# A change to a kernel

A Trainium2 kernel in raw Bass. Each change is traced through the code before it is run; then its result is given, and at the end why.

## The inputs

The reference program's inputs, by name, type and shape:

~~~text
L0_attn_x: float32 [4, 1024, 128]
L0_attn_Wqkv: float32 [8, 24]
L0_attn_bqkv: float32 [24]
L0_attn_Wr: float32 [128, 128]
L0_attn_br: float32 [128]
L0_ffn_in_proj_w: float32 [384, 128]
L0_ffn_in_proj_b: float32 [384]
L0_ffn_out_proj_w: float32 [128, 128]
L0_ffn_out_proj_b: float32 [128]
L0_ffn_gate_w: float32 [8, 128]
L0_ffn_gate_b: float32 [8]
L0_ffn_expert_w: float32 [8, 128, 128]
L0_ffn_expert_b: float32 [8, 128]
L0_ffn_ln1_w: float32 [128]
L0_ffn_ln1_b: float32 [128]
L0_ffn_ln2_w: float32 [128]
L0_ffn_ln2_b: float32 [128]
~~~

## The kernel

This version passes the check below. Parts that the changes do not touch are left out, as marked.

~~~python
from contextlib import ExitStack
import concourse.bass as bass
from concourse import mybir
B, S, D, H = 4, 1024, 128, 16
HE = D // H
NE = 8
P = 128
T = S // P
HALF = 512
TH = HALF // P
HG = 4
NG = H // HG
# ... lines 13 to 28 left out
NSLOT = len(SLOTS)
# ... lines 30 to 33 left out
SETS = [sets_of(qh) for qh in range(2)]
def is_half(qh, s):
    return sum(w for _kt, _c, _q0, w in SETS[qh][s]) < HALF
# ... lines 37 to 50 left out
UNIT = [(k, k * NPASS + i, qh, hg, n) for k in range(NSLOT) for i, (qh, hg) in enumerate(PASSES)
        for n in range(len(UNITS[qh]))]
NU = len(UNIT)
NP = NSLOT * NPASS
PASS_FIRST = [next(n for n, u in enumerate(UNIT) if u[1] == gp) for gp in range(NP)] + [NU]
GROUP_FIRST = [0]
# ... lines 57 to 59 left out
UNITS_OF = [[] for _ in range(GROUP_FIRST[-1])]
# ... lines 61 to 65 left out
FIRST_UNIT = [u[0] for u in UNITS_OF]
SETS_ALL = len(UNITS_OF)
PAIRS = 3
def pair(g, i):
    return (2 * g + i) % PAIRS
NPB = 8
LAG = 3
RING = 3
LEAD = 10
NVB = 4
V_OF = [k % NVB for k in range(NSLOT)]
LAST_HALF = (1, B - 1, 1)
# ... lines 78 to 88 stand in the diff
              "rope0": ("DVE", 1.9, 0.1), "rope1": ("DVE", 1.1, 0.1), "keep": ("SP", 1.0, 2.5), "sq": ("POOL", 3.3, 0.2),
              "roots": ("ACT", 0.4, 1.6), "centre": ("DVE", 1.5, 0.1), "scale": ("DVE", 1.6, 0.1), "exp": ("ACT", 0.3, 0.2),
              "pick0": ("DVE", 1.3, 0.1), "pick1": ("DVE", 1.4, 0.1), "pick2": ("DVE", 1.4, 0.1), "pick3": ("DVE", 1.0, 0.1),
# ... lines 92 to 97 stand in the diff
    if x[2] in PIECES:
        n, pe, _free, dve = JOB_TIMES[x[2]]
        return n * pe + (n - 1) * 0.8 + 0.3 + dve
# ... lines 101 to 108 left out
def all_turns():
    out, ends = {}, {}
    def p1(b):
        def x(name, j, b_=b):
            return ("p1", b_, name, j)
# ... lines 114 to 129 left out
        def x(name, n=0):
            b_, j_ = before_half(b, j, n)
            return (work, b_, name, j_)
# ... lines 133 to 149 left out
    def p2(b, j):
        def x(name, n=0):
            b_, j_ = before_half(b, j, n)
            return ("p2", b_, name, j_)
# ... lines 154 to 180 left out
    def p3(b, j):
        def x(name, n=0):
            b_, j_ = before_half(b, j, n)
            return ("p3", b_, name, j_)
        def last(name, n):
            b_, j_ = before_half(b, j, n)
            return ("p3", b_, name, TH * j_ + TH - 1)
        k = slot_of(1, b)
# ... lines 189 to 199 stand in the diff
        out[x("pick0")] = [x("exp"), last("e1", 2)]
        for c in range(1, 4):
# ... lines 202 to 208 stand in the diff
            out[("p3", b, "e1", t)] = [("p3", b, "e0", t), ("p3", *((b, "moe", t - 2) if t >= 2 else (b - 1, "moe", T + t - 2)))]
            out[("p3", b, "moe", t)] = [("p3", b, "e1", t), x("bias")]
        out[x("stats2")] = [last("moe", 0)]
# ... lines 212 to 229 left out
BEFORE_TURNS = ([("p1", 0, "stats", 0), ("p1", 0, "root", 0), ("p1", 0, "stats", 1), ("p1", 0, "root", 1), ("p0", 0, "pairs", 0),
                 ("p1", 0, "rows", 0), ("p1", 0, "xT", 0), ("p0", 0, "bound", 0), ("p1", 0, "rows", 1), ("p0", 0, "roots", 0),
                 ("p1", 0, "q", 0), ("p1", 0, "k", 0), ("p1", 0, "parts_out", 0), ("p1", 0, "xT", 1), ("p1", 0, "v", 0),
# ... lines 233 to 239 stand in the diff
    done = {("p1", 0, "load", j): 0.0 for j in range(2)}
    for x in BEFORE_TURNS + list(done):
        waits.pop(x, None)
        done[x] = 0.0
    latest = {}
    followers = {x: [y for y in waits if x in waits[y]] for x in waits}
    def late(x):
        if x not in latest:
            latest[x] = min([ends[x] * UNIT_TIME if x in ends else 1e9] + [late(y) for y in followers[x]]) - takes(x) - (2.0 if x[2] in PIECES else 1.0)
        return latest[x]
    for x in reversed(list(waits)):
        late(x)
    pending = sorted(waits, key=late)
    clock = {"PE": 0.0, "ACT": 0.0, "DVE": 0.0, "POOL": 0.0, "SP": 0.0}
# ... lines 254 to 262 stand in the diff
        if x[2] == "q" and len(uses) >= 2:
            u = uses[-2]
            if done.get((u[0], u[1], "parts_out", u[3]), 1e9) > t or (u[0] == "p2" and done.get((u[0], u[1], "sq", u[3]), 1e9) > t):
                return False
        if x[2] == "v":
            k = slot_of(0 if x[0] == "p1" else 1, x[1])
            if k >= NVB and p < 2 * ((k - NVB + 1) * GB + LAG):
                return False
        return True
    def operands(x, t):
        if x[2] in ("e0", "e1"):
            if (x[1], x[3] // TH) != LAST_HALF[1:]:
                return ready(x, t, NPOINT)
            before = [y for y in waits[x] if y[2] in ("e0", "e1")] + [(*x[0:2], "bias", (x[3] - 2) // TH)]
# ... lines 277 to 300 left out
    def finish(x):
        _n, _pe, free, dve = JOB_TIMES[x[2]]
# ... lines 303 to 305 left out
        done[x] = begin + dve + 0.1
    for p in range(NPOINT):
        g = p // 2
        units = UNITS_OF[g]
        at_point.append([])
        if p % 2 == 0:
            if units[0] % UB == 0:
# ... lines 313 to 334 stand in the diff
        if room and open_job:
            x, c = open_job
# ... lines 337 to 345 stand in the diff
        others(t, p, True)
    for gp in range(NP):
        done.setdefault(("evacuated", gp), clock["PE"] + 3.0)
# ... lines 349 to 356 left out
    pending.sort(key=left, reverse=True)
    first = len(jobs)
    while pending or begun:
# ... lines 360 to 369 left out
        if clock["DVE"] <= t:
            x = next((x for x in pending if x[2] not in PIECES and turn_time(x)[0] == "DVE" and ready(x, t, NPOINT)), None)
            if begun and begun[0][1] <= t and ready(begun[0][0], t, NPOINT) and (x is None or left(begun[0][0]) > left(x)):
                x, _end = begun.pop(0)
# ... lines 374 to 382 stand in the diff
                clock["DVE"] = t1 + dve
                done[x] = t1 + dve + 0.1
# ... lines 385 to 390 left out
        assert t < 1200, (t, begun, pending[:3])
    before = [(*x, c, c == PIECES.get(x[2], 1) - 1) for x in BEFORE_TURNS for c in range(PIECES.get(x[2], 1))]
# ... lines 393 to 399 stand in the diff
assert [x[:4] for x in TURNS if x[2] in PIECES] == JOBS
PLACE = {x[:4]: -1 for x in BEFORE}
PLACE.update({x[:4]: p for p in range(NPOINT) for x in DURING[p]})
# ... lines 403 to 414 left out
def done(job):
    return JOB[job] + 1
# ... lines 417 to 424 left out
def build(nc, x_d, wqkv_d, bqk_d, bv_d, wr_d, br_d, win_d, binqk_d, binv_d, wo_d, bo_d, wg_d, bg_d, we_d, be_d,
          l1w_d, l1b_d, l2w_d, l2b_d, cos_d, sin_d, pairs_d, ident_d, seen_d, later_d, headsum_d, iota8_d, pick_rows_d, count_d, out_d):
    ctx = ExitStack()
    with ctx:
        def sb(name, shape, dt=F32):
            return ctx.enter_context(nc.sbuf_tensor(name, shape, dt))
        def sem(name):
            return ctx.enter_context(nc.semaphore(name))
# ... lines 433 to 439 left out
        x2_d = dram("x2", [B, 2, P, TH, D])
        xn_d = dram("xn", [B, 2, P, TH, D])
        ident = sb("ident", [P, P])
# ... lines 443 to 459 left out
        we = sb("we", [P, NE * D])
        be = sb("be", [NE, D])
        l1w = sb("l1w", [P, D])
        l1b = sb("l1b", [P, D])
        l2w = sb("l2w", [P, D])
        l2b = sb("l2b", [P, D])
# ... lines 466 to 471 left out
        probs = [sb(f"probs{i}", [P, 2, HALF]) for i in range(NPB)]
        num = [sb(f"num{i}", [P, HALF]) for i in range(2)]
# ... lines 474 to 477 left out
        shift = sb("shift", [P, NSLOT])
# ... lines 479 to 483 left out
        xT = [sb(f"xT{a}", [P, 2, HALF]) for a in range(2)]
# ... lines 485 to 493 left out
        tops = sb("tops", [P, 3])
# ... lines 495 to 503 left out
        xrow0 = sb("xrow0", [P, T, D])
        xrow = sb("xrow", [P, T, D])
# ... lines 506 to 519 left out
        attT = [sb(f"attT{a}", [P, TH, P]) for a in range(2)]
        xr3 = sb("xr3", [P, TH, D])
        x2r = sb("x2r", [P, TH, D])
        y = sb("y", [P, 2, TH, D])
        x1 = sb("x1", [P, TH, D])
        x1T = [sb(f"x1T{i}", [P, TH, P]) for i in range(2)]
# ... lines 526 to 531 left out
        G = [sb(f"G{i}", [P, TH, NE]) for i in range(2)]
        GT = sb("GT", [NE, TH, P])
        x1b = [sb(f"x1b{i}", [P, TH, D]) for i in range(2)]
        prod = sb("prod", [P, 2, NE // 2, D])
# ... lines 536 to 541 stand in the diff
        first_weights_in = sem("first_weights_in")
        bv_in = sem("bv_in")
# ... lines 544 to 551 left out
        side_done = sem("side_done")
        side_free = sem("side_free")
# ... lines 554 to 559 left out
        rows_ready = [sem(f"rows_ready{i}") for i in range(3)]
# ... lines 561 to 569 left out
        probs_raw = sem("probs_raw")
        probs_masked = sem("probs_masked")
        group_done = sem("group_done")
# ... lines 573 to 586 left out
        num_out = [sem(f"num_out{i}") for i in range(2)]
# ... lines 588 to 591 left out
        rden_in = [sem(f"rden_in{a}") for a in range(2)]
        att_ready = [sem(f"att_ready{a}") for a in range(2)]
# ... lines 594 to 604 stand in the diff
        y_out = [sem(f"y_out{j}") for j in range(2)]
        NARROW = [(headsum[:, :], xrow[:, 0, 0:H], headsum_d), (pick_rows[:, :, :], xrow[:, TH:T, :], pick_rows_d)]
# ... lines 607 to 626 left out
        def bank_of(job):
            i = JOB_BANK[JOB[job]]
# ... lines 629 to 634 stand in the diff
            engine.wait_ge(side_free, done((("p1", "p2")[a], b, "k", j)))
            use = part_count(a, b, j)
# ... lines 637 to 641 left out
        def _(sp):
            def bc(ap):
                return ap.unsqueeze(0).broadcast_to([P, ap.shape[0]])
            def rows_of(dst, b, j):
                return dst[b].rearrange("(t p) d -> p t d", p=P)[:, TH * j:TH * j + TH, :]
# ... lines 647 to 671 left out
            def exact(k):
# ... lines 673 to 690 left out
                if a == 0:
                    if k:
                        sp.wait_ge(group_done, GROUP_OF[k * UB + 1 - NPB] + 1)
                    for i in range(2):
                        rows = mrow_d[k, i].rearrange("g h s -> (g h) s")
# ... lines 696 to 713 left out
            def sums(a, b, name, i):
# ... lines 715 to 720 left out
                if name == "nat_in":
# ... lines 722 to 726 left out
                    rows = num_d[k, i].rearrange("g h v s -> (g h) v s")
# ... lines 728 to 735 left out
            def turn(work, b, name, i):
# ... lines 737 to 743 left out
                if work == "p2" and name == "load":
                    if b:
                        sp.wait_ge(rows_out, 32 * (2 * (b - 1) + i + 1))
                    else:
                        sp.wait_ge(narrowed, n_narrow)
                    sp.dma_start(xrow[:, TH * i:TH * i + TH, :], rows_of(x_d, b, i)).then_inc(x_in[1][i], 16)
                if name == "keep":
                    sp.wait_ge(xn_ready, 2 * b + i + 1)
                    sp.dma_start(x2_d[b, i], xrow[:, TH * i:TH * i + TH, :]).then_inc(rows_out, 16)
                    sp.dma_start(xn_d[b, i], xn[:, :, :]).then_inc(rows_out, 16)
                if work == "p3" and name == "load":
                    n = 2 * b + i
                    sp.wait_ge(rows_out, 32 * (n + 1))
                    if n:
                        b0, j0 = before_half(b, i)
                        sp.wait_ge(side_free, done(("p3", b0, "out", j0)))
# ... lines 760 to 771 stand in the diff
                sp.dma_start(t[:], d).then_inc(first_weights_in, 16)
            sp.dma_start(bv[:, :], bc(bv_d)).then_inc(bv_in, 16)
# ... lines 774 to 782 left out
            for gp in range(2, NP):
                first = max(PASS_FIRST[gp] - LEAD, PASS_FIRST[gp - RING + 1] if gp >= RING else 0)
                if gp % NPASS == 2:
                    first = max(first, PASS_FIRST[gp - 2])
# ... lines 787 to 802 left out
            for j in range(2):
                sp.wait_ge(y_out[j], 16 * B)
        @block.tensor
        def _(pe):
# ... lines 807 to 810 left out
            def start_job(job):
                if FREE_AT[JOB[job]]:
                    pe.wait_ge(side_free, FREE_AT[JOB[job]])
# ... lines 814 to 821 stand in the diff
            def project(a, b, w, name, j, c, last):
                job = ("p1" if a == 0 else "p2", b, name, j)
                work = job[0]
                if name in ("xT", "rT"):
                    out = start_job(job)
                    src = (xrow0[:, TH * j:TH * j + TH, :] if a == 0 else xn if name == "xT" else rope)
                    pe.wait_ge(xn_ready if a and name == "xT" else rows_ready[a], 2 * b + j + 1)
                    for t in range(TH):
                        ins = pe.transpose(out[:, t * P:(t + 1) * P], src[:, t, :], ident[:, :])
                    ins.then_inc(side_done, 1)
                if name in ("q", "k"):
# ... lines 833 to 845 stand in the diff
                if name == "norm":
                    out = start_job(job)
# ... lines 848 to 853 left out
                    ins.then_inc(side_done, 1)
                if name == "top":
# ... lines 856 to 859 left out
                    ins.then_inc(side_done, 1)
# ... lines 861 to 866 left out
                if name == "shift":
                    out = start_job(job)
                    pe.wait_ge(gap_ready, b + 1)
                    pe.matmul(out[:, 0:1], ones[0:1, :], sh1[:, :], start=True, stop=True).then_inc(side_done, 1)
            def combine(a, b, w, name, i, c, last):
                work = "p2" if a == 0 else "p3"
                job = (work, b, name, i)
                if name == "num":
# ... lines 875 to 879 left out
                    ins.then_inc(side_done, 1)
                if name == "att_turned":
# ... lines 882 to 885 left out
                    ins.then_inc(side_done, 1)
                if name == "out":
                    out = bank_of(job) if c else start_job(job)
                    if not c and (a, b, i) == LAST_HALF:
# ... lines 890 to 896 stand in the diff
                if name not in PIECES:
                    return
                job = (work, b, name, i)
                if name == "pairs":
                    out = start_job(job)
                    pe.matmul(out[0:VC, 0:VC], pairs[:, 0, :], pairs[:, 1, :], start=True, stop=True).then_inc(side_done, 1)
                if name == "bound":
                    out = start_job(job)
                    pe.wait_ge(first_total, 1)
                    pe.matmul(out[:, 0:1], ones[0:VC, :], total[:, :], start=True, stop=True).then_inc(side_done, 1)
                if work == "p1":
                    if name == "suffix":
                        out = bank_of(job) if c else start_job(job)
                        if (b, i, c) == (0, 1, 0):
                            pe.wait_ge(weights_in, 16 * n_weights)
# ... lines 912 to 918 stand in the diff
                        project(0, b, wqkv, name, i, c, last)
                if work == "p2":
# ... lines 921 to 924 left out
                if work == "p3":
                    if name in ("num", "att_turned", "out"):
                        combine(1, b, wo, name, i, c, last)
                    if name == "x1T":
# ... lines 929 to 935 stand in the diff
                        job_read((work, b, "x1T", i))
                        for t in range(TH):
                            ins = pe.matmul(out[:, t * NE:(t + 1) * NE], x1T[i][:, t, :], wg[:, :], start=True, stop=True)
                        ins.then_inc(side_done, 1)
                    if name == "GT":
                        out = start_job(job)
                        pe.wait_ge(G_ready, 2 * b + i + 1)
                        for t in range(TH):
                            ins = pe.transpose(out[0:NE, t * P:(t + 1) * P], G[i][:, t, :], ident[:, :])
                        ins.then_inc(side_done, 1)
                    if name == "bias":
# ... lines 947 to 960 stand in the diff
                s = UNITS[qh][i][0]
                u = gp % RING
                if s == 0:
                    pe.wait_ge(qs_in[u], landed(gp))
                if g == 0:
                    pe.wait_ge(side_free, N_SCORES)
                else:
                    pe.wait_ge(probs_raw, FIRST_UNIT[g - 1] + 1)
# ... lines 969 to 978 left out
            def value_group(g):
# ... lines 980 to 991 left out
                last = s == len(SETS[qh]) - 1
# ... lines 993 to 1044 left out
            def tail():
# ... lines 1046 to 1066 left out
        def _(act):
            def evacuate(gp):
                act.wait_ge(group_done, GROUP_FIRST[gp + 1])
                if gp >= 2:
# ... lines 1071 to 1074 left out
                    else:
                        act.wait_ge(num_out[gp % 2], stored_num(gp - 2))
                act.activation(num[gp % 2][:, :], acc[:, :], ACT.Copy).then_inc(acc_read, 1)
            step = [0]
            def link(ins):
                step[0] += 1
                ins.then_inc(act_step, 1)
                act.wait_ge(act_step, step[0])
            def turn(work, b, name, i):
                if (work, b, name, i) in K_BY_ACT:
                    act.wait_ge(side_done, done((work, b, name, i)))
                    act.activation(part[part_count(0, b, i) % 2][:, 1, 0, :], bank_of((work, b, name, i)), ACT.Identity, bias=bqk[:, 1:2]).then_inc(act_parts, 1)
                if (work, b, name, i) == ("p1", 0, "parts_out", 0):
                    k_out(act, 0, b, i)
                if work == "p0" and name == "roots":
                    act.wait_ge(first_square, 1)
                    link(act.activation(clw[:, :], c2w[:, :], ACT.Ln))
                    act.activation(ccw[:, :], clw[:, :], ACT.Exp, scale=0.5).then_inc(first_root, 1)
                if work == "p2" and name == "roots":
                    act.wait_ge(square_ready, b + 1)
                    link(act.activation(cl[:, :], c2[:, :], ACT.Ln))
# ... lines 1096 to 1109 stand in the diff
            act.preload_act_table_set("natural_log_exp_and_others")
            for _t, landing, d in NARROW:
                act.dma_start(landing, d).then_inc(narrow_in, 16)
            act.wait_ge(narrow_in, 16 * n_narrow)
            for t, landing, _d in NARROW:
                act.activation(t, landing, ACT.Copy).then_inc(narrowed, 1)
            for t, d in BROADCAST:
                act.dma_start(t[:, :], d.unsqueeze(0).broadcast_to([P, d.shape[0]])).then_inc(weights_in, 16)
# ... lines 1118 to 1123 left out
            for n in range(NU):
# ... lines 1125 to 1134 left out
                if len(UNITS_OF[g]) == 1:
                    low_, high = sorted((pair(g, 0), pair(g, 1)))
                    src = scores[:, low_:high + 1:high - low_, :, 0:HALF // 2]
                    dst = probs[n % NPB][:, :, :].rearrange("p a (c s) -> p a c s", c=2)
                else:
                    src = scores[:, pair(g, n - FIRST_UNIT[g]), :, :].rearrange("p c s -> p (c s)")
                    dst = probs[n % NPB][:, :, :].rearrange("p c s -> p (c s)")
# ... lines 1142 to 1155 left out
        def _(pool):
# ... lines 1157 to 1161 left out
            def link(ins):
                step[0] += 1
                ins.then_inc(pool_step, 1)
                pool.wait_ge(pool_step, step[0])
            def root(w, n, ts):
# ... lines 1167 to 1170 left out
            def squares(a, b, j):
                pool.wait_ge(side_free, done(("p2", b, "k", j)))
                if 2 * b + j:
                    pool.wait_ge(side_done, done(("p2", b if j else b - 1, "norm", 1 - j)))
# ... lines 1175 to 1177 left out
            def turn(work, b, name, i):
# ... lines 1179 to 1184 left out
                if work == "p3":
# ... lines 1186 to 1188 left out
                        root(3, 2 * b + i, slice(0, TH))
                    if name == "moe":
                        pool.wait_ge(products_ready, b * T + i + 1)
# ... lines 1192 to 1198 stand in the diff
                if not diag:
                    return
                a = SLOTS[k][0]
                buf = probs[n % NPB]
                pool.wait_ge(probs_raw, n + 1)
# ... lines 1204 to 1228 left out
        def _(dve):
            step = [0]
            def link(ins):
                step[0] += 1
                ins.then_inc(dve_step, 1)
                dve.wait_ge(dve_step, step[0])
            def written(job):
                dve.wait_ge(side_done, done(job))
                return bank_of(job)
            def freeing(ins):
# ... lines 1239 to 1244 stand in the diff
                return row[:, :].unsqueeze(1).broadcast_to([P, n, row.shape[1]])
            def moments(w, src, j):
                for t in range(TH):
                    ins = dve.bn_stats(stats[w][:, TH * j + t, :], src[:, t, :])
                link(ins)
                for t in range(TH):
                    ins = dve.bn_aggr(mv[w][:, TH * j + t, :], stats[w][:, TH * j + t, :])
                ins.then_inc(var_ready[w], 1)
            def normalised(dst, src, w, t, c):
                return dve.tensor_scalar(dst, src, mv[w][:, t, 0:1], rstd[w][:, c:c + 1], ALU.subtract, ALU.mult)
            def centred_with(w, dst, weight):
                for t in range(TH):
                    ins = dve.scalar_tensor_tensor(out=dst[:, t, :], in0=dst[:, t, :], scalar=mv[w][:, t, 0:1], in1=weight[:, :],
                                                   op0=ALU.subtract, op1=ALU.mult)
                link(ins)
            def scaled_with(w, out, src, added):
                for t in range(TH):
                    ins = dve.scalar_tensor_tensor(out=out[:, t, :], in0=src[:, t, :], scalar=rstd[w][:, t:t + 1],
                                                   in1=added(t), op0=ALU.mult, op1=ALU.add)
                return ins
            def project(a, b, bias, vbias, name, j):
# ... lines 1266 to 1268 left out
                    freeing(dve.tensor_copy(xT[a][:, int(name == "rT") if a else j, :], written(job)))
# ... lines 1270 to 1286 left out
                if name == "v":
                    src = written(job)
                    k = slot_of(a, b)
                    last = max((i for i in range(k) if V_OF[i] == V_OF[k]), default=None)
# ... lines 1291 to 1362 left out
            def combine(a, b, name, i):
# ... lines 1364 to 1370 left out
                if name == "rden":
                    dve.wait_ge(nat_in[a], 32 * (n + 1))
                    if a == 0:
# ... lines 1374 to 1380 left out
                        dve.scalar_tensor_tensor(out=nat[a][:, :], in0=sfx[b % 2][:, own], scalar=weight, in1=nat[a][:, :],
                                                 op0=ALU.mult, op1=ALU.add).then_inc(nat_whole, 1)
                    else:
                        dve.reciprocal(den[a][:, :], den[a][:, :]).then_inc(rden_ready[a], 1)
                if name == "att" and (a, b, i) == LAST_HALF:
# ... lines 1386 to 1388 left out
                    tt(att[:, :, :].rearrange("p t (f h) -> p t h f", f=HE), tot[:, :, :, 0:HE],
                       rden[:, :, :].unsqueeze(3).broadcast_to([P, TH, H, HE]), ALU.mult).then_inc(att_ready[a], 1)
                elif name == "att":
                    dve.wait_ge(rden_in[a], 16 * (n + 1))
                    if a == 0:
                        dve.wait_ge(nat_whole, n + 1)
                    if n:
# ... lines 1396 to 1411 stand in the diff
                    first_bound(name)
                if work == "p1":
# ... lines 1414 to 1416 left out
                    if name == "rows":
# ... lines 1418 to 1420 left out
                        ins.then_inc(rows_ready[0], 1)
# ... lines 1422 to 1438 left out
                if work == "p2":
# ... lines 1440 to 1455 left out
                    if name in ("rope0", "rope1"):
# ... lines 1457 to 1467 left out
                        else:
                            tt(even, even, rtmp[0][:, :, :, :], ALU.subtract)
                            tt(odd, odd, rtmp[1][:, :, :, :], ALU.add).then_inc(rows_ready[1], 1)
# ... lines 1471 to 1474 left out
                if work == "p3":
                    n = 2 * b + i
                    if name == "pre":
# ... lines 1478 to 1498 stand in the diff
                        job_read(job)
                        link(dve.tensor_reduce(gsum[:, :], gl[:, :, :], AX.X, ALU.max))
                        tt(gl[:, :, :], gl[:, :, :], wide(gsum), ALU.subtract).then_inc(gates_shifted, 1)
# ... lines 1502 to 1541 stand in the diff
                g = G[n % 2]
                if c == 0:
# ... lines 1544 to 1564 left out
            def exact(k):
# ... lines 1566 to 1574 left out
                for hg in range(NG):
                    for h in range(HG):
                        for t in range(T):
                            dve.wait_ge(m_scores, i + 1)
                            rows = scores[:, i % PAIRS, :, :].rearrange("p c s -> p (c s)")
# ... lines 1580 to 1684 left out
~~~

## The check

Each version is built for the chip and then run in the instruction-level simulator with its race detector on. The run must end, and the outputs must be finite and agree with the reference within bounds. A version can fail by a data race, a semaphore race, a deadlock, NaN or inf, wrong values, a read of memory that it has not written, or a refusal by the build. The simulator fills memory that was never written with NaN and refuses most reads of bytes that still belong to an earlier tile. The race detector takes semaphore waits and drains, with what follows from them, as order. Queue order serves between TensorE's matmuls and transposes, except in the row-tile case below; on another engine it does not order a compute instruction's write after an earlier compute instruction's read, whatever the distance. It also counts as data races, when nothing orders them, two engines on one PSUM bank and 32-partition quadrant, reads included; two matmuls from different row tiles of one tiling mode into one bank and quadrant; and two Pool instructions in which different Q7 cores both read or both write the same 16 partitions, the cores being counted from each operand's start partition. A wait on an engine's compute instruction covers its earlier compute instructions. Most reads of SBUF or PSUM bytes last written under another tensor's name are refused, padding included.

## Change 1, to the kernel above

~~~diff
--- before.py
+++ after.py
@@ -78,11 +78,11 @@
 def evacuated(gp):
     g = GROUP_FIRST[gp + 1] - 1 + LAG
     return FIRST_UNIT[g] if g < SETS_ALL else NU
-JOB_TIMES = {"xT": (1, 1.0, 0.8, 0.8), "rT": (1, 1.0, 0.8, 0.8), "q": (2, 0.65, 1.6, 1.6), "k": (2, 0.65, 1.6, 1.6),
-             "v": (2, 0.6, 1.1, 1.1), "norm": (1, 0.6, 0.5, 0.5), "top": (1, 0.5, 0.9, 0.9), "tops": (1, 0.4, 0.5, 3.2),
-             "shift": (1, 0.2, 0.2, 0.2), "suffix": (2, 0.65, 1.6, 1.6), "num": (1, 1.0, 0.8, 0.8), "att_turned": (1, 1.0, 0.8, 0.8),
-             "out": (2, 0.7, 0.8, 0.8), "x1T": (1, 1.0, 0.8, 0.8), "gate": (1, 0.6, 0.25, 0.8), "GT": (1, 0.9, 0.8, 0.8),
-             "bias": (2, 0.5, 0.8, 0.8), "e0": (2, 0.7, 0.75, 0.75), "e1": (2, 0.7, 0.75, 1.5)}
+JOB_TIMES = {"xT": (1, 1.0, 0.8, 0.8), "rT": (1, 1.0, 0.8, 0.8), "q": (1, 1.1, 1.6, 1.6), "k": (1, 1.1, 1.6, 1.6),
+             "v": (1, 0.95, 1.1, 1.1), "norm": (1, 0.6, 0.5, 0.5), "top": (1, 0.5, 0.9, 0.9), "tops": (1, 0.4, 0.5, 3.2),
+             "shift": (1, 0.2, 0.2, 0.2), "suffix": (1, 1.0, 1.6, 1.6), "num": (1, 1.0, 0.8, 0.8), "att_turned": (1, 1.0, 0.8, 0.8),
+             "out": (1, 1.1, 0.8, 0.8), "x1T": (1, 1.0, 0.8, 0.8), "gate": (1, 0.6, 0.25, 0.8), "GT": (1, 0.9, 0.8, 0.8),
+             "bias": (1, 0.75, 0.8, 0.8), "e0": (1, 1.1, 0.75, 0.75), "e1": (1, 1.1, 0.75, 1.5)}
 TURN_TIMES = {"load": ("SP", 0.5, 3.0), "stats": ("DVE", 1.9, 0.1), "root": ("POOL", 1.3, 0.2), "rows": ("DVE", 1.2, 0.1), "parts_out": ("SP", 3.0, 2.5),
               "num_out": ("SP", 0.6, 2.5), "nat_in": ("SP", 1.0, 3.0), "rden": ("DVE", 0.6, 0.1), ("p2", "rden"): ("DVE", 2.0, 0.0),
               "rden_out": ("SP", 0.5, 2.2), "rden_in": ("SP", 0.5, 2.8), "pre": ("DVE", 0.8, 0.1), "att": ("DVE", 0.8, 0.1),
@@ -92,6 +92,8 @@
               "moe": ("POOL", 1.7, 0.2), "load2": ("SP", 0.5, 3.0), "x2": ("DVE", 0.8, 0.1), "stats2": ("DVE", 1.9, 0.1),
               "root2": ("POOL", 1.3, 0.2), "centre2": ("DVE", 1.8, 0.1), "scale2": ("DVE", 1.6, 0.1), "store": ("SP", 0.5, 2.5)}
 PIECES = {name: v[0] for name, v in JOB_TIMES.items()}
+def by_act(x):
+    return x[2] in ("e1", "x1T", "GT", "att_turned") or (x[2] == "e0" and (x[1], x[3] // TH) != LAST_HALF[1:])
 def turn_time(x):
     return TURN_TIMES.get((x[0], x[2])) or TURN_TIMES[x[2]]
 def takes(x):
@@ -189,11 +191,13 @@
         out[x("load")] = [("p2", b, "keep", j), x("out", 1)]
         out[x("pre")] = [x("load")]
         sums("p3", 1, b, j)
-        out[x("out")] += [x("store", 2)]
+        alone = (1, b, j) == LAST_HALF
+        if not alone:
+            out[x("out")] += [x("store", 2)]
         out[x("stats")] = [x("out")]
         out[x("root")] = [x("stats")]
         out[x("centre")] = [x("stats")]
-        out[x("scale")] = [x("centre"), x("root"), x("bias", 1)]
+        out[x("scale")] = [x("centre"), x("root")] + ([] if alone else [x("bias", 1)])
         out[x("x1T")] = [x("scale"), last("e1", 2)]
         out[x("gate")] = [x("x1T"), x("pick3", 1)]
         out[x("exp")] = [x("gate")]
@@ -202,7 +206,7 @@
             out[x(f"pick{c}")] = [x(f"pick{c - 1}")]
         out[x("GT")] = [x("pick3"), x("bias", 1)]
         out[x("bias")] = [x("GT"), last("moe", 2)]
-        out[x("load2")] = [("p2", b, "keep", j), x("scale2", 1)]
+        out[x("load2")] = [("p2", b, "keep", j)] + ([] if alone else [x("scale2", 1)])
         out[x("x2")] = [x("load2")]
         for t in range(TH * j, TH * j + TH):
             out[("p3", b, "e0", t)] = [x("pick3"), ("p3", *((b, "e1", t - 1) if t else (b - 1, "e1", T - 1)))]
@@ -233,7 +237,8 @@
                  ("p1", 0, "q", 1), ("p1", 0, "k", 1), ("p1", 0, "parts_out", 1), ("p1", 0, "v", 1), ("p1", 0, "suffix", 1), ("p1", 0, "suffix", 0)])
 PIECES.update(pairs=1, bound=1)
 NPOINT = 2 * SETS_ALL
-UNIT_TIME = 1.25
+UNIT_TIME = 1.15
+LATE = 0.5
 DVE_AHEAD = 1.5
 def schedule():
     waits, ends = all_turns()
@@ -254,9 +259,6 @@
     banks, jobs, uses = [0.0], [], [x for x in BEFORE_TURNS if x[2] == "q"]
     at_point, open_job = [], None
     exps = {}
-    tail = [x for x in pending if x[0:2] == ("p3", B - 1) and (x[3] if x[2] not in ("e0", "e1", "moe", "num", "num_out") else x[3] // TH) == 1]
-    side_left = sum(JOB_TIMES[x[2]][0] * JOB_TIMES[x[2]][1] for x in pending if x[2] in PIECES and x not in tail)
-    credit = 0.0
     def ready(x, t, p):
         if any(done.get(y, 1e9) > t for y in waits[x]):
             return False
@@ -313,22 +315,23 @@
                 done[("slot", units[0] // UB)] = clock["PE"]
             if g:
                 clock["PE"] = max(clock["PE"], exps[FIRST_UNIT[g - 1]] + 0.1)
-            clock["PE"] += 0.26 * len(units)
+            clock["PE"] += 0.22 * len(units)
             for n in units:
-                clock["ACT"] = max(clock["ACT"], clock["PE"] + 0.2) + 1.0
-                exps[n] = clock["ACT"]
+                clock["ACT"] = max(clock["ACT"], clock["PE"] + 0.08) + 1.0
+                exps[n] = clock["ACT"] + 0.12
                 for gp in range(NP):
                     if evacuated(gp) == n:
-                        clock["ACT"] += 0.65
+                        clock["ACT"] += 0.48
                         done[("evacuated", gp)] = clock["ACT"] + 1.5
         elif g >= LAG:
-            clock["PE"] += 0.57 * len(UNITS_OF[g - LAG])
+            clock["PE"] += 0.49 * len(UNITS_OF[g - LAG])
         t = clock["PE"]
         others(t, p, False)
-        credit = min(credit + side_left / (NPOINT - p), 1.5)
         room = p % 2 or len(units) > 1
-        if room and open_job is None and banks[-1] <= t and credit > 0 and p + 4 < NPOINT:
-            x = next((x for x in pending if x[2] in PIECES and ready(x, t, p) and (p % 2 or PIECES[x[2]] == 1 or x[0] == "p2")), None)
+        if room and open_job is None and banks[-1] <= t and p + 4 < NPOINT:
+            ahead = t + (0.49 * len(UNITS_OF[g - LAG]) if p % 2 == 0 and g >= LAG else 0.0) - exps[FIRST_UNIT[g]] - 0.1
+            x = next((x for x in pending if x[2] in PIECES and ready(x, t, p)
+                      and (x[0] == "p2" or ahead + JOB_TIMES[x[2]][0] * JOB_TIMES[x[2]][1] <= LATE or late(x) < t)), None)
             if x:
                 open_job = (x, 0)
                 jobs.append(x)
@@ -337,9 +340,6 @@
             n, pe, _free, _dve = JOB_TIMES[x[2]]
             place(x, t, c)
             clock["PE"] += pe
-            if x not in tail:
-                credit -= pe
-                side_left -= pe
             open_job = (x, c + 1) if c + 1 < n else None
             if c + 1 == n:
                 finish(x)
@@ -374,9 +374,9 @@
                 for c in range(PIECES[x[2]]):
                     place(x, t, c)
                 _n, _pe, free, dve = JOB_TIMES[x[2]]
-                if x[2] == "e1":
-                    clock["ACT"] = max(clock["ACT"], t) + 0.8
-                    t1, free, dve = clock["ACT"], 0.1, 0.75
+                if by_act(x):
+                    clock["ACT"] = max(clock["ACT"], t) + (0.9 if x[2] in ("e0", "e1") else 0.6)
+                    t1, free, dve = clock["ACT"], 0.1, 0.75 if x[2] == "e1" else 0.1
                 else:
                     t1 = t
                 banks.append(t1 + free + 0.1)
@@ -393,7 +393,8 @@
     n_before = [x for x in BEFORE_TURNS if x[2] in PIECES]
     return before, at_point[:NPOINT], sum(at_point[NPOINT:], []), n_before + jobs
 BEFORE, DURING, AFTER, JOBS = schedule()
-BY_ACT_ORDER = [x[:4] for x in AFTER if x[2] == "e1" and x[5]]
+BY_ACT_ORDER = [x[:4] for x in AFTER if by_act(x) and x[5]]
+LATE_JOBS = {x[:4] for x in AFTER}
 BY_ACT = set(BY_ACT_ORDER)
 K_BY_ACT = [x[:4] for x in BEFORE if x[2] == "k" and x[5]]
 TURNS = [x for x in BEFORE + sum(DURING, []) + AFTER if x[5]]
@@ -536,6 +537,12 @@
         psum4 = sb("psum4", [P, 2, NE // 2, D])
         moe = sb("moe", [P, 2, D])
         moe1 = sb("moe1", [P, D])
+        def y_of(n):
+            return xrow0[:, 0:TH, :] if n == 2 * B - 1 else y[:, n % 2, :, :]
+        def x1_of(n):
+            return xrow0[:, TH:T, :] if n == 2 * B - 1 else x1[:, :, :]
+        def x2_of(n):
+            return xrow[:, 0:TH, :] if n == 2 * B - 1 else x2r[:, :, :]
         scores = ctx.enter_context(nc.psum_tensor("scores", [P, PAIRS, 2, HALF], F32))
         acc = ctx.enter_context(nc.psum_tensor("acc", [P, HALF], F32))
         side = ctx.enter_context(nc.psum_tensor("side", [P, HALF], F32))
@@ -594,11 +601,12 @@
         rows_out = sem("rows_out")
         xn_in = sem("xn_in")
         x2_in = sem("x2_in")
+        x2_last = sem("x2_last")
         gates_shifted = sem("gates_shifted")
         gates_exp = sem("gates_exp")
         G_ready = sem("G_ready")
         products_ready = sem("products_ready")
-        act_products = sem("act_products")
+        act_read = sem("act_read")
         act_parts = sem("act_parts")
         moe_ready = sem("moe_ready")
         y_ready = sem("y_ready")
@@ -629,6 +637,10 @@
             return scores[:, i // 2, i % 2, :] if i < SPARE else side[:, :]
         def weights_by_feature(k, i):
             return probs[(k * UB + i) % NPB][:, :, :].rearrange("p c s -> p (c s)")
+        def products(b, t, c):
+            if ("p3", b, "e%d" % c, t) in LATE_JOBS:
+                return probs[t % 2][:, c, :].rearrange("p (e d) -> p e d", d=D)
+            return prod[:, c, :, :]
         def half_block(g, h):
             return h if pair(g, 0) < pair(g, 1) else (h + 2) % HG
         def k_out(engine, a, b, j):
@@ -760,12 +772,14 @@
                     sp.dma_start(xr3[:, :, :], xn_d[b, i]).then_inc(xn_in, 16)
                 if work == "p3" and name == "load2":
                     n = 2 * b + i
-                    if n:
+                    if n and n < 2 * B - 1:
                         sp.wait_ge(y_ready, n)
-                    sp.dma_start(x2r[:, :, :], x2_d[b, i]).then_inc(x2_in, 16)
+                    if n == 2 * B - 1:
+                        sp.wait_ge(rows_out, 32 * 2 * B)
+                    sp.dma_start(x2_of(n), x2_d[b, i]).then_inc(x2_in if n < 2 * B - 1 else x2_last, 16)
                 if work == "p3" and name == "store":
                     sp.wait_ge(y_ready, 2 * b + i + 1)
-                    sp.dma_start(rows_of(out_d, b, i), y[:, i, :, :]).then_inc(y_out[i], 16)
+                    sp.dma_start(rows_of(out_d, b, i), y_of(2 * b + i)).then_inc(y_out[i], 16)
             for j in range(2):
                 sp.dma_start(xrow0[:, TH * j:TH * j + TH, :], rows_of(x_d, 0, j)).then_inc(x_in[0][j], 16)
             for t, d in FIRST:
@@ -814,8 +828,6 @@
                 return bank_of(job)
             def job_read(job):
                 pe.wait_ge(side_free, done(job))
-            def two_tiles(c):
-                return range(2 * c, 2 * c + 2)
             def signal(ins, last):
                 if last:
                     ins.then_inc(side_done, 1)
@@ -833,13 +845,12 @@
                     out = bank_of(job) if c else start_job(job)
                     if not c:
                         job_read((work, b, "rT" if a else "xT", j))
-                    half = slice(256 * c, 256 * c + 256)
-                    signal(pe.matmul(out[:, half], w[:, int(name == "k"), :], xT[a][:, a or j, half], start=True, stop=True), last)
+                    signal(pe.matmul(out[:, :], w[:, int(name == "k"), :], xT[a][:, a or j, :], start=True, stop=True), last)
                 if name == "v":
                     out = bank_of(job) if c else start_job(job)
                     if not c:
                         job_read((work, b, "xT", j))
-                    for t in two_tiles(c):
+                    for t in range(TH):
                         ins = pe.matmul(out[:, t * D:(t + 1) * D], xT[a][:, 0 if a else j, t * P:(t + 1) * P], w[:, 2, :],
                                         start=True, stop=True)
                     signal(ins, last)
@@ -890,7 +901,7 @@
                         job_read((work, b, "att_turned", i))
                     elif not c:
                         pe.wait_ge(att_ready[a], 2 * b + i + 1)
-                    for t in two_tiles(c):
+                    for t in range(TH):
                         ins = pe.matmul(out[:, t * D:(t + 1) * D], attT[a][:, t, :], w[:, :], start=True, stop=True)
                     signal(ins, last)
             def turn(work, b, name, i, c, last):
@@ -912,7 +923,7 @@
                         if not c:
                             job_read((work, b, "v", 1))
                         v = v9[V_OF[slot_of(0, b)]]
-                        for t in two_tiles(c):
+                        for t in range(TH):
                             ins = pe.matmul(out[:, t * P:(t + 1) * P], v[:, TH * i + t, 0:HE, :].rearrange("p f h -> p (f h)"), later[:, :], start=True, stop=True)
                         signal(ins, last)
                     else:
@@ -929,7 +940,7 @@
                         out = start_job(job)
                         pe.wait_ge(rows_ready[2], 2 * b + i + 1)
                         for t in range(TH):
-                            ins = pe.transpose(out[:, t * P:(t + 1) * P], x1[:, t, :], ident[:, :])
+                            ins = pe.transpose(out[:, t * P:(t + 1) * P], x1_of(2 * b + i)[:, t, :], ident[:, :])
                         ins.then_inc(side_done, 1)
                     if name == "gate":
                         out = start_job(job)
@@ -947,14 +958,13 @@
                         out = bank_of(job) if c else start_job(job)
                         if not c:
                             job_read((work, b, "GT", i))
-                        for t in two_tiles(c):
+                        for t in range(TH):
                             ins = pe.matmul(out[:, t * D:(t + 1) * D], GT[:, t, :], be[:, :], start=True, stop=True)
                         signal(ins, last)
                     if name in ("e0", "e1"):
                         out = bank_of(job) if c else start_job(job)
-                        half = slice(256 * c, 256 * c + 256)
-                        first = HALF * int(name[1]) + 256 * c
-                        signal(pe.matmul(out[:, half], x1T[i // TH][:, i % TH, :], we[:, first:first + 256], start=True, stop=True), last)
+                        first = HALF * int(name[1])
+                        signal(pe.matmul(out[:, :], x1T[i // TH][:, i % TH, :], we[:, first:first + HALF], start=True, stop=True), last)
             def scores_set(g, shifted):
                 n = FIRST_UNIT[g]
                 k, gp, qh, hg, i = UNIT[n]
@@ -1096,14 +1106,21 @@
                     act.activation(cc[:, :], cl[:, :], ACT.Exp, scale=0.5).then_inc(square_root, 1)
                 if work == "p2" and name == "exp":
                     act.activation(em[:, b:b + 1], shift[:, b:b + 1], ACT.Exp).then_inc(em_ready, 1)
-                if (work, b, name, i) in BY_ACT:
-                    act.wait_ge(G_ready, 2 * b + i // TH + 1)
-                    act.wait_ge(side_done, done((work, b, name, i)))
-                    act.wait_ge(products_ready, b * T + i)
-                    src = bank_of((work, b, name, i)).rearrange("p (e d) -> p e d", d=D)
-                    for e in range(NE // 2):
-                        ins = act.activation(prod[:, 1, e, :], src[:, e, :], ACT.Copy, scale=G[i // TH][:, i % TH, NE // 2 + e:NE // 2 + e + 1])
-                    ins.then_inc(act_products, 1)
+                job = (work, b, name, i)
+                if job in BY_ACT:
+                    act.wait_ge(side_done, done(job))
+                    src = bank_of(job)
+                    if name in ("e0", "e1"):
+                        act.wait_ge(G_ready, 2 * b + i // TH + 1)
+                        act.wait_ge(products_ready, b * T + i - 1)
+                        c = int(name[1])
+                        for e in range(NE // 2):
+                            ins = act.activation(products(b, i, c)[:, e, :], src[:, e * D:(e + 1) * D], ACT.Copy, scale=G[i // TH][:, i % TH, NE // 2 * c + e:NE // 2 * c + e + 1])
+                    else:
+                        dst = {"x1T": x1T[i], "GT": GT, "att_turned": attT[1]}[name]
+                        rows = NE if name == "GT" else P
+                        ins = act.activation(dst[:, :, :].rearrange("p t s -> p (t s)"), src[0:rows, :], ACT.Copy)
+                    ins.then_inc(act_read, 1)
                 if work == "p3" and name == "exp":
                     act.wait_ge(gates_shifted, 2 * b + i + 1)
                     act.activation(ga[:, :, :], gl[:, :, :], ACT.Exp).then_inc(gates_exp, 1)
@@ -1192,7 +1209,7 @@
                         pool.wait_ge(side_free, done(("p3", b, "bias", i // TH)))
                         link(pool.tensor_tensor(moe[:, :, :], psum4[:, i % 2, 0:2, :], psum4[:, i % 2, 2:4, :], ALU.add))
                         link(pool.tensor_tensor(moe1[:, :], moe[:, 0, :], moe[:, 1, :], ALU.add))
-                        pool.tensor_tensor(y[:, i // TH, i % TH, :], moe1[:, :], x1b[i // TH][:, i % TH, :], ALU.add).then_inc(moe_ready, 1)
+                        pool.tensor_tensor(y_of(2 * b + i // TH)[:, i % TH, :], moe1[:, :], x1b[i // TH][:, i % TH, :], ALU.add).then_inc(moe_ready, 1)
             def mask(n):
                 k, _gp, qh, _hg, i = UNIT[n]
                 _s, _pairs, diag = UNITS[qh][i]
@@ -1239,6 +1256,10 @@
                 ins.then_inc(side_free, 1)
             def job_read(job):
                 dve.wait_ge(side_free, done(job))
+            def read_by_act(job):
+                dve.wait_ge(act_read, BY_ACT_ORDER.index(job) + 1)
+                dve.wait_ge(side_free, done(job) - 1)
+                dve.sem_inc(side_free, 1)
             def tt(out, in0, in1, op):
                 return dve.tensor_tensor(out, in0, in1, op)
             def over_tiles(row, n):
@@ -1396,16 +1417,16 @@
                         dve.wait_ge(side_done, done((work, *before_half(b, i)[:1], "out", before_half(b, i)[1])))
                     tt(attT[a][:, :, :].rearrange("p t s -> p (t s)"), nat[a][:, :], rdenb[a][:, :], ALU.mult).then_inc(att_ready[a], 1)
                 if name == "att_turned":
-                    freeing(dve.tensor_copy(attT[a][:, :, :].rearrange("p t s -> p (t s)"), written(job)))
+                    read_by_act(job)
                 if name == "out":
                     src = written(job).rearrange("p (t d) -> p t d", d=D)
                     if a == 0:
                         rows = xrow[:, TH * i:TH * i + TH, :]
                         freeing(tt(rows, src, rows, ALU.add))
                     else:
-                        if b:
+                        if b and n < 2 * B - 1:
                             dve.wait_ge(y_out[i], 16 * b)
-                        freeing(tt(y[:, i, :, :], src, xr3[:, :, :], ALU.add))
+                        freeing(tt(y_of(n), src, xr3[:, :, :], ALU.add))
             def turn(work, b, name, i):
                 job = (work, b, name, i)
                 if work == "p0":
@@ -1478,21 +1499,27 @@
                         dve.wait_ge(xn_in, 16 * (n + 1))
                         link(tt(xr3[:, :, :], xr3[:, :, :], over_tiles(bo, TH), ALU.add))
                     if name == "x2":
-                        dve.wait_ge(x2_in, 16 * (n + 1))
-                        link(tt(x2r[:, :, :], x2r[:, :, :], over_tiles(l2b, TH), ALU.add))
+                        if n < 2 * B - 1:
+                            dve.wait_ge(x2_in, 16 * (n + 1))
+                        else:
+                            dve.wait_ge(x2_last, 16)
+                        link(tt(x2_of(n), x2_of(n), over_tiles(l2b, TH), ALU.add))
                     if name in ("num", "rden", "att", "att_turned", "out"):
                         combine(1, b, name, i)
                     if name == "stats":
                         job_read(("p3", b, "out", i))
-                        moments(2, y[:, i, :, :], 0)
+                        moments(2, y_of(n), 0)
                     if name == "centre":
                         dve.wait_ge(var_ready[2], n + 1)
-                        centred_with(2, y[:, i, :, :], l1w)
+                        centred_with(2, y_of(n), l1w)
                     if name == "scale":
                         dve.wait_ge(root_ready[2], n + 1)
-                        scaled_with(2, x1, y[:, i, :, :], lambda t: l1b[:, :]).then_inc(rows_ready[2], 1)
+                        scaled_with(2, x1_of(n), y_of(n), lambda t: l1b[:, :]).then_inc(rows_ready[2], 1)
                     if name == "x1T":
-                        freeing(dve.tensor_copy(x1T[i][:, :, :].rearrange("p t s -> p (t s)"), written(job)))
+                        if job in BY_ACT:
+                            read_by_act(job)
+                        else:
+                            freeing(dve.tensor_copy(x1T[i][:, :, :].rearrange("p t s -> p (t s)"), written(job)))
                     if name == "gate":
                         src = written(job)[:, 0:TH * NE].rearrange("p (t e) -> p t e", e=NE)
                         freeing(tt(gl[:, :, :], src, over_tiles(bg, TH), ALU.add))
@@ -1502,40 +1529,44 @@
                     if name in ("pick0", "pick1", "pick2", "pick3"):
                         pick(n, int(name[4]))
                     if name == "GT":
-                        freeing(dve.tensor_copy(GT[:, :, :].rearrange("e t s -> e (t s)"), written(job)[0:NE, :]))
+                        if job in BY_ACT:
+                            read_by_act(job)
+                        else:
+                            freeing(dve.tensor_copy(GT[:, :, :].rearrange("e t s -> e (t s)"), written(job)[0:NE, :]))
                     if name == "bias":
                         src = written(job).rearrange("p (t d) -> p t d", d=D)
                         if n >= 2:
                             dve.wait_ge(moe_ready, TH * (n - 1))
-                        freeing(tt(x1b[i][:, :, :], src, x1[:, :, :], ALU.add))
+                        freeing(tt(x1b[i][:, :, :], src, x1_of(n), ALU.add))
                         job_read(job)
                     if name in ("e0", "e1"):
                         c = int(name[1])
                         src = written(job).rearrange("p (e d) -> p e d", d=D)
-                        if not c and b * T + i:
-                            dve.wait_ge(products_ready, b * T + i)
                         if job in BY_ACT:
-                            dve.wait_ge(act_products, BY_ACT_ORDER.index(job) + 1)
-                            dve.wait_ge(side_free, done(job) - 1)
-                            dve.sem_inc(side_free, 1)
+                            read_by_act(job)
                         else:
-                            freeing(tt(prod[:, c, :, :], src, G[i // TH][:, i % TH, 4 * c:4 * c + 4].unsqueeze(2).broadcast_to([P, 4, D]),
+                            if not c and b * T + i:
+                                dve.wait_ge(products_ready, b * T + i)
+                            if job in LATE_JOBS:
+                                dve.wait_ge(probs_raw, NU)
+                                dve.wait_ge(group_done, len(UNITS_OF))
+                            freeing(tt(products(b, i, c), src, G[i // TH][:, i % TH, 4 * c:4 * c + 4].unsqueeze(2).broadcast_to([P, 4, D]),
                                        ALU.mult))
                         if c:
                             if b * T + i >= 2:
                                 dve.wait_ge(moe_ready, b * T + i - 1)
                             job_read(("p3", b, "e0", i))
                             job_read(job)
-                            tt(psum4[:, i % 2, :, :], prod[:, 0, :, :], prod[:, 1, :, :], ALU.add).then_inc(products_ready, 1)
+                            tt(psum4[:, i % 2, :, :], products(b, i, 0), products(b, i, 1), ALU.add).then_inc(products_ready, 1)
                     if name == "stats2":
                         dve.wait_ge(moe_ready, b * T + TH * i + TH)
-                        moments(3, y[:, i, :, :], 0)
+                        moments(3, y_of(n), 0)
                     if name == "centre2":
                         dve.wait_ge(var_ready[3], n + 1)
-                        centred_with(3, y[:, i, :, :], l2w)
+                        centred_with(3, y_of(n), l2w)
                     if name == "scale2":
                         dve.wait_ge(root_ready[3], n + 1)
-                        scaled_with(3, y[:, i, :, :], y[:, i, :, :], lambda t: x2r[:, t, :]).then_inc(y_ready, 1)
+                        scaled_with(3, y_of(n), y_of(n), lambda t: x2_of(n)[:, t, :]).then_inc(y_ready, 1)
             def wide(v):
                 return v[:, :].unsqueeze(2).broadcast_to([P, TH, NE])
             def pick(n, c):
~~~

### Trace

**1. The diff in order.**
- JOB_TIMES: every side job becomes one piece. `by_act` names e1, x1T, GT, att_turned, and e0 outside the last half.
- `all_turns`: for LAST_HALF, out drops `store 2`, scale drops `bias 1`, load2 drops `scale2 1`.
- `schedule`: new constants, no credit, an `ahead` test, and an ACT model for `by_act`. `LATE_JOBS` holds the AFTER jobs.
- `y_of`, `x1_of`, `x2_of`: for n=7 these are xrow0[0:4], xrow0[4:8] and xrow[0:4].
- Semaphores: `x2_last` is new and `act_products` becomes `act_read`.
- `products`: late tiles use probs[t%2][:, c].
- SP: load2 and store use the new views. PE: full-bank matmuls.
- ACT: evacuates late e0/e1/x1T/GT/att_turned. DVE: `read_by_act`. Pool: `y_of`.

**2. Full-width matmuls.** q/k write `out[:, :]`, 128 by 512 fp32, or 2048 bytes, exactly one bank. The e jobs take `we[:, first:first + HALF]`: e0 columns 0..511, e1 columns 512..1023, the whole of NE*D=1024. v, out, suffix and bias run `for t in range(TH)` over columns 0..511, each matmul standing alone with `start=True` where the flag is printed, so cleared written-bits lose no sum. With n=1, c is only 0 and `last` is true, so side_done rises once per job. Every printed use of `two_tiles` has been replaced.

**3. The schedule's new names.** `ahead` reads `exps[FIRST_UNIT[g]]`. At even p the unit loop has just stored it; at odd p the previous point did. `g >= LAG` guards g-3. No printed read of `credit`, `tail` or `side_left` remains.

**4. The handoff from ACT to DVE to PE.** Could PE reuse a bank, or read x1T, too soon? ACT ends with `.then_inc(act_read, 1)`. DVE waits `BY_ACT_ORDER.index(job) + 1`, then `side_free >= done(job) - 1`, then increments. Example: done(job)=50. DVE waits until 49 earlier frees have landed, so its increment makes 50, and a later DVE instruction issues after it. PE's `job_read` at 50 therefore implies ACT's read and write have finished. Both lists come from AFTER, so the index matches ACT's order. All printed increments of side_free are on DVE.

**5. Destinations of ACT's copies.** x1T[i] is [128,4,128], flattened to 512. Its old readers are PE's gate and e jobs of n-2; `last("e1", 2)` puts them before the x1T transposes, and side_done covers earlier PE work. GT uses source rows 0:8 against [8,512]; bias(n-1) precedes it through `x("bias", 1)`. attT[1] is written after the att_turned transposes; its reader, out, waits for `job_read`. PSUM reads and SBUF fp32 writes are legal on ScalarE. A late x1T skipped by ACT would be a fault, but DVE and ACT both test membership in the same `BY_ACT`. att_turned has no such test on DVE. It belongs to LAST_HALF, whose data need the last evacuation, so it falls in AFTER.

**6. Product buffers.** Is `products_ready >= b*T + i - 1` on ACT one too few? For b=3, i=2 it waits 25: sums of tiles 0..24 are complete, including tile 24 (i=0), the last user of probs[0]. For i=3 it waits 26, completing i=1. Two buffers make the distance two correct. For i=0 it waits 23 and for i=7 it waits 30. All of ACT's e jobs are late, so none write single-buffered `prod`. If e0 is early and e1 late, the sum reads prod[:,0] and probs[:,1], each under the name its writer used. DVE's e0 in the last half waits the stricter `b*T + i`.

**7. probs against attention.** DVE explicitly waits `probs_raw` NU and all of `group_done`. ACT has no such wait in the changed branch. `evacuated(NP-1)` is NU, and `evacuate` waits `group_done >= GROUP_FIRST[NP]`, the total group count. If ACT calls that before AFTER, every value matmul reading probs has finished. The call sits in lines left out; PE's tail order does too. The schedule marks evacuations done after the points, which agrees. Pool's masks precede the value reads they feed.

**8. xrow0 for n=7.** DVE writes y_of(7) after `written(out)`. PE's out comes after batch 3's xT transposes, and a wait on PE covers its earlier instructions. DVE's own old reads are followed by linked waits. x1_of(7) is separate from x1, so bias(6) no longer needs to precede scale(7). PE's x1T, DVE's bias and Pool's y all use matching helpers. Pool's y write waits for side_free of bias(7), after scale(7) has read y_of(7). The dropped `y_out` wait concerned y[:,1], which n=7 does not touch.

**9. xrow for n=7.** load2 waits `rows_out >= 32 * 2 * B`, 256. Eight keeps of two DMAs at 16 give exactly 256. Thus the DMA of xrow[0:4] has read its source and x2_d[3,1] has landed. Keep waits `xn_ready` 8, so DVE's normalising reads are behind it. The DVE read waits `x2_last` 16, a private semaphore. For n<7, x2_in still reaches 16..112 in order. Final y_out values are 64 and 64.

**10. Shared statistics.** `stats[3]`, `mv[3]` and `rstd[3]` have one set. Could stats2(7) run before centre2(6) or scale2(6)? The printed dependency of stats2 is only `last("moe", 0)`; the previous load2 edge constrained x2 and scale2, not stats2, but gave scale2(6) more remaining path. Removing it lowers that priority. During the last e tiles DVE is modelled with about 0.75 for e0, then ACT 0.9 and 0.75 for e1, so it may be busy. However, stats2(7) also needs the last moe, Pool 1.7 plus 0.2, giving DVE a gap. Work for n=6 can also fit during root, exp and x1T of n=7. Lines 212 to 229 may add an edge. The printed lines do not decide a reversal.

**11. First-stage statistics.** stats(7) follows out(7), which needs the final evacuation. scale(6) leads through gate, exp, picks and gate(7), a long path, so it is favoured. Gate buffers remain guarded by `x("pick3", 1)`, GT by `bias 1`.

**12. Deadlock.** Engines follow one TURNS order. ACT's wait for products of tile i-2 refers to an earlier e1. load2(7) waits for keeps, which its dependencies place earlier. No cycle appears.

**13. Weighing.** No fault is established. The riskiest new access is ACT's unguarded late write to probs, closed by `act.wait_ge(group_done, GROUP_FIRST[gp + 1])` in the final evacuation if that precedes AFTER. The next risk is stats2(7) overtaking scale2(6), which would be a race or wrong values. The forecast is a pass.

Verdict before the run: it passes the check (chance of passing: 69 in 100).

### Result

The version passed the check. It also gave the right result on a Trainium2 chip.

## Why change 1 passed

A near version failed with a semaphore race:

~~~text
SemaphoreRace: DVE (I-26080) waits for semaphore $174 x2_in >= 112, which can be met by SP (I-1472) (incremented it to 112) and also by SP (I-1476) (incremented it to 128): on hardware the wait may pass after either.
~~~

From that version to this one:

~~~diff
--- before.py
+++ after.py
@@ -602,4 +602,5 @@
         xn_in = sem("xn_in")
         x2_in = sem("x2_in")
+        x2_last = sem("x2_last")
         gates_shifted = sem("gates_shifted")
         gates_exp = sem("gates_exp")
@@ -776,5 +777,5 @@
                     if n == 2 * B - 1:
                         sp.wait_ge(rows_out, 32 * 2 * B)
-                    sp.dma_start(x2_of(n), x2_d[b, i]).then_inc(x2_in, 16)
+                    sp.dma_start(x2_of(n), x2_d[b, i]).then_inc(x2_in if n < 2 * B - 1 else x2_last, 16)
                 if work == "p3" and name == "store":
                     sp.wait_ge(y_ready, 2 * b + i + 1)
@@ -1499,5 +1500,8 @@
                         link(tt(xr3[:, :, :], xr3[:, :, :], over_tiles(bo, TH), ALU.add))
                     if name == "x2":
-                        dve.wait_ge(x2_in, 16 * (n + 1))
+                        if n < 2 * B - 1:
+                            dve.wait_ge(x2_in, 16 * (n + 1))
+                        else:
+                            dve.wait_ge(x2_last, 16)
                         link(tt(x2_of(n), x2_of(n), over_tiles(l2b, TH), ALU.add))
                     if name in ("num", "rden", "att", "att_turned", "out"):
~~~

The easiest place to break was the last `load2`. For n=7 it skips `sp.wait_ge(y_ready, n)`, because `x2_of(7)` lies in `xrow` and no longer reuses `x2r`. The remaining wait, `sp.wait_ge(rows_out, 32 * 2 * B)`, is 256 = 8 keeps of 32. It protects xrow and the stored x2, but does not say that load 6 has landed or that DVE has waited for it.

With both loads on `x2_in`, load 6 brings the count to 112 and load 7 to 128. The near version's message names that pair against DVE's wait for 112. The Trainium skill's DMA page gives the reason: a DMA's increments come from engines that finish independently, so two DMAs in flight on one semaphore can fill a count before the first has landed. DVE could then read a stale `x2r`.

Here `x2_in if n < 2 * B - 1 else x2_last` sends load 7 elsewhere, and DVE waits `x2_last` 16. `x2_in` ends at 7 × 16 = 112. Before the change, `y_ready` at 7 held load 7 until `scale2` of n=6, after DVE's `x2` wait, so sharing was safe. The deciding rule comes from the message and the skill page.

The trace in hindsight. Step 9 decided it: it found `x2_last` at 16 "a private semaphore" and `x2_in` reaching "16..112 in order". It did not say that dropping `y_ready` puts loads 6 and 7 in flight together, and step 13 ranked other accesses as riskier. Step 7 (the final evacuation before late writes to probs) and step 5 (att_turned in AFTER) rested partly on left-out lines or inference; step 10 was left undecided. The pass settles that the build kept these orders without a race or wrong values in the simulator; the chip's right result is one more run.

To carry over. When a DMA gets its own buffer and loses the wait that kept it behind the previous load, check whether both loads still increment one semaphore; two in flight need separate semaphores when a wait counts only the first.
